# A change to a kernel

A Trainium2 kernel in raw Bass. Each change is traced through the code before it is run; then its result is given, and at the end why.

## The inputs

From the reference program:

~~~python
kernel_name = 'mk_xattn_seq_d1_seqx_r4_8c71c4'
~~~

The reference program's inputs, by name, type and shape:

~~~text
x: float32 [4, 512, 256]
ctx_1024: float32 [4, 1024, 256]
L0_xattn_sa_wq: float32 [256, 256]
L0_xattn_sa_bq: float32 [256]
L0_xattn_sa_wk: float32 [256, 256]
L0_xattn_sa_bk: float32 [256]
L0_xattn_sa_wv: float32 [256, 256]
L0_xattn_sa_bv: float32 [256]
L0_xattn_sa_wo: float32 [256, 256]
L0_xattn_sa_bo: float32 [256]
L0_xattn_ca_wq: float32 [256, 256]
L0_xattn_ca_bq: float32 [256]
L0_xattn_ca_wk: float32 [256, 256]
L0_xattn_ca_bk: float32 [256]
L0_xattn_ca_wv: float32 [256, 256]
L0_xattn_ca_bv: float32 [256]
L0_xattn_ca_wo: float32 [256, 256]
L0_xattn_ca_bo: float32 [256]
L0_xattn_ln1_g: float32 [256]
L0_xattn_ln1_b: float32 [256]
L0_xattn_ln2_g: float32 [256]
L0_xattn_ln2_b: float32 [256]
L0_xattn_ln3_g: float32 [256]
L0_xattn_ln3_b: float32 [256]
L0_xattn_router_w: float32 [256, 8]
L0_xattn_router_b: float32 [8]
L0_xattn_e_w1: float32 [8, 256, 1024]
L0_xattn_e_b1: float32 [8, 1024]
L0_xattn_e_w2: float32 [8, 1024, 256]
L0_xattn_e_b2: float32 [8, 256]
~~~

## The kernel

This version passes the check below. Parts that the changes do not touch are left out, as marked.

~~~python
import concourse.bass as bass
from concourse import mybir
from contextlib import ExitStack
F32 = mybir.dt.float32
BF16 = mybir.dt.bfloat16
I32 = mybir.dt.int32
U32 = mybir.dt.uint32
ACT = mybir.ActivationFunctionType
ALU = mybir.AluOpType
X = mybir.AxisListType.X
P = 128
B, S, SE, D = 4, 512, 1024, 256
H, HD = 16, 16
E, FF = 8, 1024
DC, FC = D // P, FF // P
QT, ET = S // P, SE // P
FT = 2
TT = B * QT
TOK = B * S
G = 4
UNITS = H // G
EPS = 1e-5
NEG = -1e30
SCALE = HD ** -0.5
PARTS = 3
Q_PART = [0, 0, 0, 1, 1, 2]
K_PART = [0, 1, 2, 0, 1, 0]
NG = len(Q_PART)
KR = NG * HD
KM = KR + PARTS
SLOT_TILES = TOK * 2 // P + E
VS, AS = 2, 3
PB = 3
VW = HD + 1
SPLITS = 10
AHEAD_ROWS = 4
CAP = TOK + P
ROW = D + 2
LAST_BATCH = TT - QT
EARLY = 2
EARLY_TILES = 4
EARLY_LEAST = 2
CHOICE, PLACING = 2 * QT + 4, 9
def chosen(b):
    return b * (CHOICE + PLACING) + CHOICE + (b == B - 1)
UNIT_LIST = [(b, 0, u) for b in range(2) for u in range(UNITS)]
# ... lines 47 to 51 left out
UNIT_NO = {unit: n for n, unit in enumerate(UNIT_LIST)}
def max_groups(kind):
    if kind:
        return [((j,), q, SE) for j in range(G) for q in range(QT)]
    return [((0, 1, 2, 3), 0, P), ((0, 1, 2, 3), 1, 2 * P)] + [((j, j + 1), q, (q + 1) * P) for q in (2, 3) for j in (0, 2)]
def score_groups(kind, kt):
    wide = 1 if kind or kt < 2 else 2 if kt == 2 else 4
    return [tuple(range(j, j + wide)) for j in range(0, G, wide)]
def key_tiles(kind):
    return ET if kind else QT
def closing_unit(b, s):
    if s < 4:
        return b, 0, 2 * (s % 2) + 1
    return b, 1, 2 * ((s - 4) // 2 if s < 8 else s - 8) + 1
STEPS = (
# ... lines 67 to 79 left out
def in_order():
    main, maxima = [], []
    for n, (b, kind, u) in enumerate(UNIT_LIST):
        for kt in range(key_tiles(kind)):
            groups = score_groups(kind, kt)
            for i, js in enumerate(groups):
                main.append(("score", n, kt, js, i == len(groups) - 1))
        for js, q, keys in max_groups(kind):
            maxima.append(("max", n, js, q, keys))
        maxima.append(("max_rows", n))
    weighs = [("weigh", n, kt) for n, (b, kind, u) in enumerate(UNIT_LIST) for kt in range(key_tiles(kind))]
# ... lines 91 to 106 left out
    order = [("load_x", 0), ("load_ctx", 0), ("load_res", 0), ("constants",), ("more_constants",)]
    at = dict.fromkeys(tracks, 0)
    for letter in STEPS:
        ev = tracks[letter][at[letter]]
        at[letter] += 1
        order.append(ev)
        k = ev[0]
# ... lines 114 to 125 left out
        elif k == "norm" and ev[2] == 0 and ev[1] + 1 < B:
            order.append(("add_bias", ev[1] + 1))
    assert all(at[letter] == len(track) for letter, track in tracks.items())
    rows, spread = [], []
    for ev in order:
        spread.append(ev)
# ... lines 132 to 135 left out
        if ev[0] == "place":
            rows += [("scatter", ev[1] * QT + t, k) for t in range(QT) for k in range(2)]
        if ev[0] == "weigh" and rows:
            spread.append(rows.pop(0))
    assert not rows
    order = spread
    for step, behind in ((("pads",), ("choose", B - 2)), (("first_row",), ("att_turn", B - 1, 1)), (("experts", 0), ("norm", B - 1, 1)), (("experts", 1), ("route", B - 1)),
# ... lines 143 to 145 left out
ORDER = in_order()
class Numbers:
# ... lines 148 to 173 left out
    def last_pv(self, b, kind, u):
        return self.pv[UNIT_NO[b, kind, u], key_tiles(kind) - 1]
    def last_max(self, n):
        js, q, keys = max_groups(UNIT_LIST[n][1])[-1]
        return self.v["max", n, js, q, keys]
NO = Numbers()
SPLIT_AT = [ev[1:] for ev in ORDER if ev[0] == "split"]
def decoder_layer(nc, a, out):
    ctx = ExitStack()
    with ctx:
        def sb(name, shape, dt=F32):
            return ctx.enter_context(nc.sbuf_tensor(name, shape, dt))
        def sem(name):
            return ctx.enter_context(nc.semaphore(name))
        slots_dram = nc.dram_tensor("slots_in", (E * CAP, ROW), F32).ap()
        y_dram = nc.dram_tensor("token_out", (3 * TOK + P, D), F32).ap()
# ... lines 190 to 199 left out
        before_b = sb("before_b", [P, P], BF16)
        ones_b = sb("ones_b", [P, P], BF16)
        logits = sb("logits", [P, TT, E])
        ident = sb("ident", [P, P])
        ident_b = sb("ident_b", [P, P], BF16)
        ln_gb = sb("ln_gb", [P, 6, D])
        stats = sb("stats", [P, QT, 6])
        mv = sb("mv", [P, QT, 2])
        rstd = sb("rstd", [P, QT])
        neg_half = sb("neg_half", [P, QT])
        router_b = sb("router_b", [P, E])
        v_slot = [ctx.enter_context(nc.psum_tensor(f"v_slot{i}", [P, 1024], F32)) for i in range(VS)]
        a_bank = [ctx.enter_context(nc.psum_tensor(f"a_bank{i}", [P, 512], F32)) for i in range(AS)]
        o_bank = ctx.enter_context(nc.psum_tensor("o_bank", [P, 512], F32))
        first_in, wv_in = sem("first_in"), sem("wv_in")
        bias_in, more_bias_in = sem("bias_in"), sem("more_bias_in")
        const_in = sem("const_in")
        cross_in = sem("cross_in")
        const_made = sem("const_made")
        const_cast = sem("const_cast")
        w_in = [sem("w_in0"), sem("w_in1")]
        route = sem("route")
        rank_full = sem("rank_full")
        slots_ready = sem("slots_ready")
        scattered = sem("scattered")
        xt_in, ctx_in, x_in = sem("xt_in"), sem("ctx_in"), sem("x_in")
        v_full, v_free = sem("v_full"), sem("v_free")
        a_full, a_free = sem("a_full"), sem("a_free")
        rest_done = sem("rest_done")
        middle_done = sem("middle_done")
        split_done = sem("split_done")
        stack_in = [sem(f"stack_in{s}") for s in range(SPLITS)]
        masked = sem("masked")
        maxp_step = sem("maxp_step")
        maxp_ready = sem("maxp_ready")
        max_in = [sem(f"max_in{i}") for i in range(AHEAD_ROWS)]
        pv_done = sem("pv_done")
        o_out = sem("o_out")
        recip_done = sem("recip_done")
        stats_done, mean_ready, eps_added, rstd_ready = sem("stats_done"), sem("mean_ready"), sem("eps_added"), sem("rstd_ready")
        y_ready = sem("y_ready")
        bias_added = sem("bias_added")
        centred, scaled = sem("centred"), sem("scaled")
        kept = sem("kept")
        passed = sem("passed")
        last_wo = sb("w_ca_wo", [P, DC, D])
        router_w = sb("w_router", [P, DC, E])
        bias = {n: sb("b_" + n, [P, DC]) for n in ("sa_bq", "sa_bk", "sa_bv", "ca_bq", "ca_bk", "ca_bv")}
        inputs = sb("inputs", [P, DC * (S + SE)])
        xt = inputs[:, 0:DC * S].rearrange("p (c t) -> p c t", c=DC)
        ctxt = inputs[:, DC * S:].rearrange("p (c t) -> p c t", c=DC)
        x_early = inputs[:, 0:(EARLY * EARLY_TILES + 2) * ROW].rearrange("p (g d) -> p g d", d=ROW)
        xres = sb("xres", [P, QT, D])
        y_cross = sb("y_cross", [P, QT, D])
        o_t = sb("o_t", [P, DC, S])
        y_self = sb("y_self", [P, QT, D])
        pad_rows = y_self[:, :, :].rearrange("p q d -> p (q d)")[:, 0:ROW]
        pad_i = sb("pad_i", [P, 1], I32)
        early_f = sb("early_f", [P, E])
        early_tiles_i = sb("early_tiles_i", [P, E], I32)
        early_first_i = sb("early_first_i", [P, EARLY + 1], I32)
        early_end_i = sb("early_end_i", [P, E], I32)
        expert_from = sb("expert_from", [P, E])
        from_i = sb("from_i", [P, E], I32)
        route_space = sb("route_space", [P, QT * (8 + 2 * E + 2 + 2 * E + E // 2 + E + 2)])
        b1 = sb("b1", [P, E * FC])
        gelu_warm = sb("gelu_warm", [P, 1])
        att_ctx = ExitStack()
        def sba(name, shape, dt=F32):
            return att_ctx.enter_context(nc.sbuf_tensor(name, shape, dt))
        w = {n: sba("w_" + n, [P, DC, D]) for n in ("sa_wq", "sa_wk", "sa_wv", "sa_wo", "ca_wq", "ca_wk", "ca_wv")}
        w["ca_wo"] = last_wo
        out_b = sba("out_b", [P, 2, D])
        mask_q = sba("mask_q", [P, P], BF16)
        parts = [sba(f"parts{i}", [P, PARTS, S], BF16) for i in range(2)]
        rest = [sba(f"rest{i}", [P, S]) for i in range(2)]
        self_stacks = [t[:, :, :].rearrange("p o n -> p (o n)").bitcast(BF16).rearrange("p (h t) -> p h t", h=H) for t in big]
        q_stack = [self_stacks[0], sba("q_stack_cross", [P, H, S], BF16)]
        k_stack = [self_stacks[1], sba("k_stack_cross", [P, H, SE], BF16)]
        v_ext = [sba("v_self", [P, QT, H * VW + HD]), sba("v_cross", [P, ET, H * VW + HD])]
        probs = [sba(f"probs{i}", [P, G, S]) for i in range(PB)]
        o_sb = [sba(f"o_sb{i}", [P, S]) for i in range(2)]
        y = [y_self, y_cross]
        max_q = [sba(f"max_q{i}", [P, G * QT]) for i in range(2)]
        max_r = sba("max_r", [P, G * QT])
        max_p = [sba(f"max_p{i}", [P, PARTS, G * QT], BF16) for i in range(2)]
        max_t = [sba(f"max_t{i}", [PARTS * G * QT, P], BF16) for i in range(2)]
        recip = sba("recip", [P, QT, G])
        def by_head(v):
            return v[:, :, 0:H * VW].rearrange("p t (h e) -> p t h e", e=VW)
        xt_d = a["xT"].rearrange("(c p) t -> p c t", p=P)
        ctx_d = a["ctxT"].rearrange("(c p) t -> p c t", p=P)
        x_d = a["x"].rearrange("(t p) d -> p t d", p=P)
        N_LOADS = 3 + 1 + 2 + 6 + 1
        def split_target(s):
            if s in (0, 1, 8, 9):
                return q_stack[s // 8], 8 * (s % 2), 0, Q_PART
            if s in (2, 3):
                return k_stack[0], 8 * (s % 2), 0, K_PART
            return k_stack[1], 8 * ((s - 4) // 2), S * (s % 2), K_PART
        def stacks_of(kind, u):
            return (u // 2, 2 + u // 2) if kind == 0 else (4 + 2 * (u // 2), 5 + 2 * (u // 2), 8 + u // 2)
        def projection(s):
            if s < 2:
                return "sa_wq", xt, "sa_bq", s, 0
            if s < 4:
                return "sa_wk", xt, "sa_bk", s - 2, 0
            if s < 8:
                return "ca_wk", ctxt, "ca_bk", (s - 4) // 2, S * (s % 2)
            return "ca_wq", o_t, "ca_bq", s - 8, 0
        def load_weights(sp, e, i):
            sp.dma_start(w1[i][:, :, :], a["e_w1"][bass.ds(e, 1)].rearrange("o (c p) n -> p (o c) n", p=P)).then_inc(w_in[i], 16)
            sp.dma_start(w2[i][:, :, :], a["e_w2"][bass.ds(e, 1)].rearrange("o (c p) n -> p (o c) n", p=P)).then_inc(w_in[i], 16)
        ONE_PAIR = float.fromhex("0x1.007f000000000p+0")
        def ones_rows(stack):
            return stack[KR:KM, :, :].rearrange("p h t -> p (h t)").bitcast(F32)
        class Routing:
            def __init__(self, space, t0, t1):
# ... lines 318 to 326 left out
                self.taken = self.take(n * E // 2).bitcast(BF16)
                self.slot = self.take(n * E).rearrange("p (e t) -> p e t", e=E)
                self.slot_i = self.take(2 * n).bitcast(U32).rearrange("p (k t) -> p k t", k=2)
            def take(self, n):
                self.used += n
                return self.space[:, self.used - n:self.used]
            def choose(self, step):
                t0, n, vec = self.t0, self.n, nc.vector
                step(*[vec.max(top_val[:, t0 + t, :], logits[:, t0 + t, :]) for t in range(n)], vec.memset(self.segment, 1.0))
                step(*[vec.max_index(self.top_idx[:, t, :], top_val[:, t0 + t, :], logits[:, t0 + t, :]) for t in range(n)])
                step(vec.tensor_copy(self.idx_f, self.top_idx[:, :, 0:2].rearrange("p t k -> p k t")))
                step(vec.tensor_tensor(self.one_hot, self.idx_f.unsqueeze(3).to_broadcast([P, 2, n, E]),
                                       expert_no[:, :].unsqueeze(1).unsqueeze(1).to_broadcast([P, 2, n, E]), ALU.is_equal))
                step(vec.tensor_tensor(self.taken, self.one_hot[:, 0].rearrange("p t e -> p (t e)"),
                                       self.one_hot[:, 1].rearrange("p t e -> p (t e)"), ALU.add))
            def rank(self, bank):
                m = self.n * E
                nc.tensor.matmul(bank[:, 0:m], before_b[:, :], self.taken, start=True, stop=True)
                return nc.tensor.matmul(bank[:, m:2 * m], ones_b[:, :], self.taken, start=True, stop=True)
            def place(self, step, bank):
                n, m, vec = self.n, self.n * E, nc.vector
                within, totals = (bank[:, i * m:(i + 1) * m].rearrange("p (t e) -> p e t", e=E) for i in range(2))
                step(vec.tensor_copy(self.total, totals), vec.memset(self.segment[:, :, 0:1], 0.0))
                step(vec.tensor_tensor_scan(out=self.running.rearrange("p e t -> p (e t)"), data0=self.segment.rearrange("p e t -> p (e t)"),
                                            data1=self.total.rearrange("p e t -> p (e t)"), initial=0.0, op0=ALU.mult, op1=ALU.add))
                step(vec.tensor_tensor(self.slot, self.running, self.total, ALU.subtract))
                step(vec.tensor_tensor(self.slot, self.slot, within, ALU.add))
                step(vec.tensor_tensor(self.slot, self.slot, expert_end[:, :].unsqueeze(2).to_broadcast([P, E, n]), ALU.add))
                step(vec.tensor_tensor(self.picked, self.one_hot, self.slot.rearrange("p e t -> p t e").unsqueeze(1).to_broadcast([P, 2, n, E]),
                                       ALU.mult),
                     vec.tensor_tensor(expert_end[:, :], expert_end[:, :], self.running[:, :, n - 1], ALU.add))
# ... lines 358 to 361 left out
        def route_at(b):
            return 512 if b == B - 1 else 0
        CASTS = 8
        PER_SPLIT = 16 * NG
        def attention_sync(sp):
# ... lines 367 to 377 left out
            for ev in ORDER:
# ... lines 379 to 396 left out
                elif k == "more_loads":
# ... lines 398 to 400 left out
                    for i, n in enumerate(("sa_bo", "ca_bo")):
                        sp.dma_start(out_b[:, i, :], a[n].rearrange("(o n) -> o n", o=1).to_broadcast([P, D])).then_inc(const_in, 16)
                    for i, n in enumerate(("ln1_g", "ln1_b", "ln2_g", "ln2_b", "ln3_g", "ln3_b")):
                        sp.dma_start(ln_gb[:, i, :], a[n].rearrange("(o n) -> o n", o=1).to_broadcast([P, D])).then_inc(const_in, 16)
                    sp.dma_start(b1[:, :], a["e_b1"]).then_inc(b1_in, 16)
                    sp.dma_start(router_b[:, :], a["router_b"].rearrange("(o n) -> o n", o=1).to_broadcast([P, E])).then_inc(const_in, 16)
                elif k == "rows_in":
                    n = ev[1]
# ... lines 409 to 429 left out
            for k in range(2):
                load_tile(sp, early, nc.s_assert_within(sp.snap(end + k), 0, EARLY * EARLY_TILES + 1,
                                                        skip_runtime_bounds_check_because="each of the first experts has at most EARLY_TILES"), 0)
            sp.wait_ge(v_free, NO.v["o_turn", len(UNIT_LIST) - 1] + 1)
            sp.dma_start(b2[:, :, :], a["e_b2"].rearrange("(o e) n -> o e n", o=1).to_broadcast([P, E, D])).then_inc(moe_const, 16)
        def attention_gpsimd(pool):
            def store_tile(flow, g):
                pool.wait_ge(flow.to_ready, g + 1)
                pool.wait_ge(flow.y_evac, g + 2)
                pool.sem_inc(passed, 1)
                pool.indirect_dma_start(out=y_dram, out_offset=bass.IndirectOffsetOnAxis(ap=to_i[:, 0:1], axis=0),
                                        in_=y_row[:, :], in_offset=None).then_inc(flow.y_stored, 16)
            for ev in ORDER:
# ... lines 443 to 458 left out
                elif k == "constants":
                    nc.gpsimd.memset(neg_half[:, :], -0.5).then_inc(const_made, 1)
                    nc.gpsimd.memset(ident[:, :], 0.0).then_inc(const_made, 1)
                    nc.gpsimd.memset(mask_q[:, :], 0.0).then_inc(const_made, 1)
                    nc.gpsimd.memset(before_b[:, :], 1.0).then_inc(const_made, 1)
                    nc.gpsimd.memset(ones_b[:, :], 1.0).then_inc(const_made, 1)
                    nc.gpsimd.iota(expert_i[:, :], [[1, E]], base=0, channel_multiplier=0).then_inc(const_made, 1)
                    nc.gpsimd.iota(token_i[:, :], [[P, TT]], base=0, channel_multiplier=1).then_inc(const_made, 1)
                    pool.wait_ge(const_made, 7)
                    nc.gpsimd.affine_select(out=ident[:, :], in_=ident[:, :], compare_op=ALU.not_equal, fill=1.0, base=0,
                                            pattern=[[-1, P]], channel_multiplier=1).then_inc(const_made, 1)
                    nc.gpsimd.affine_select(out=mask_q[:, :], in_=mask_q[:, :], compare_op=ALU.is_ge, fill=NEG, base=0,
                                            pattern=[[-1, P]], channel_multiplier=1).then_inc(const_made, 1)
                    nc.gpsimd.affine_select(out=before_b[:, :], in_=before_b[:, :], compare_op=ALU.is_gt, fill=0.0, base=0,
                                            pattern=[[1, P]], channel_multiplier=-1).then_inc(const_made, 1)
                elif k == "more_constants":
                    pool.wait_ge(const_made, 10)
                    nc.gpsimd.memset(ones_rows(k_stack[1]), ONE_PAIR).then_inc(const_made, 1)
                    pool.wait_ge(const_made, 11)
                    nc.gpsimd.memset(by_head(v_ext[1])[:, :, :, HD:VW], 1.0).then_inc(const_made, 1)
                    nc.gpsimd.memset(v_ext[1][:, :, H * VW:], 0.0).then_inc(const_made, 1)
                elif k == "pads":
                    pool.wait_ge(kept, NO.ln[B - 1, 0] + 1)
# ... lines 482 to 496 left out
                elif k == "mask":
                    n, kt = ev[1:]
                    pool.wait_ge(a_free, NO.a["score", n, kt, score_groups(0, kt)[-1], True] + 1)
                    diagonal = probs[NO.tile[n, kt] % PB][:, :, kt * P:(kt + 1) * P]
                    nc.gpsimd.affine_select(out=diagonal, in_=diagonal, compare_op=ALU.is_ge, fill=0.0, base=0,
# ... lines 502 to 517 left out
                elif k == "add_bias":
                    b = ev[1]
                    if b == 0:
                        pool.wait_ge(const_in, 16 * N_LOADS)
                    pool.wait_ge(x_in, 16 * (b + 1))
                    nc.gpsimd.tensor_tensor(xres[:, :, :], xres[:, :, :], out_b[:, 0:1, :].to_broadcast([P, QT, D]), ALU.add).then_inc(bias_added, 1)
                elif k == "stats":
                    m = NO.ln[ev[1:]]
                    pool.wait_ge(mean_ready, QT * (m + 1))
                    nc.gpsimd.tensor_scalar(rstd[:, :], mv[:, :, 1], EPS, None, ALU.add).then_inc(eps_added, 1)
                    pool.wait_ge(eps_added, m + 1)
                    nc.gpsimd.tensor_tensor(rstd[:, :], rstd[:, :], neg_half[:, :], ALU.pow).then_inc(rstd_ready, 1)
                elif k == "norm":
                    b, kind = ev[1:]
                    m = NO.ln[b, kind]
                    yk, dst = y[kind], x2_all[:, b * QT:(b + 1) * QT, 0:D]
                    gam, bet = (ln_gb[:, 2 * kind + i:2 * kind + i + 1, :].to_broadcast([P, QT, D]) for i in range(2))
                    pool.wait_ge(centred, QT * (m + 1))
                    nc.gpsimd.tensor_tensor(yk[:, :, :], yk[:, :, :], gam, ALU.mult).then_inc(scaled, 1)
                    pool.wait_ge(scaled, m + 1)
                    nc.gpsimd.tensor_tensor(yk[:, :, :], yk[:, :, :], bet, ALU.add).then_inc(y_ready, 1)
                    pool.wait_ge(y_ready, m + 1)
                    if kind:
                        nc.gpsimd.tensor_copy(dst, yk[:, :, :]).then_inc(kept, 1)
                    else:
                        nc.gpsimd.tensor_tensor(dst, yk[:, :, :], out_b[:, 1:2, :].to_broadcast([P, QT, D]), ALU.add).then_inc(kept, 1)
                elif k == "scatter":
                    t, kk = ev[1:]
                    b = t // QT
                    if t % QT == 0 and kk == 0:
                        pool.wait_ge(slots_ready, 2 * (b + 1))
                        pool.wait_ge(kept, NO.ln[b, 1] + 1)
                    pool.indirect_dma_start(out=slots_dram, out_offset=bass.IndirectOffsetOnAxis(ap=batch_rows[b].slot_i[:, kk, t % QT:t % QT + 1], axis=0),
                                            in_=x2_all[:, t, :], in_offset=None).then_inc(scattered, 16)
                elif k == "experts":
                    if ev[1] == 0:
                        pool.wait_ge(early_ready, 1)
                        pool.wait_ge(scattered, 16 * 2 * LAST_BATCH)
                    early_part(pool, ev[1], lambda g: store_tile(early, g))
                elif k == "rank":
                    late = batch_rows[B - 1]
                    pool.wait_ge(slots_ready, 2 * B)
                    pool.wait_ge(kept, NO.ln[B - 1, 1] + 1)
                    pool.wait_ge(early_pads_out, 16 * EARLY * EARLY_LEAST)
                    for t in range(TT - QT, TT):
                        for kk in range(2):
                            pool.indirect_dma_start(out=slots_dram, out_offset=bass.IndirectOffsetOnAxis(ap=late.slot_i[:, kk, t - late.t0:t - late.t0 + 1], axis=0),
                                                    in_=x2_all[:, t, :], in_offset=None).then_inc(scattered_late, 16)
        def attention_tensor(pe):
            pe.wait_ge(first_in, 32)
            def v_next(ev):
                n = NO.v[ev]
                if n >= VS:
                    pe.wait_ge(v_free, n - VS + 1)
                return v_slot[n % VS]
            def a_next(n):
                if n >= AS:
                    pe.wait_ge(a_free, n - AS + 1)
                return a_bank[n % AS]
            def transpose_y(kind, n):
                for ch in range(DC):
                    bank = a_next(n + ch)
                    for q in range(QT):
                        last = nc.tensor.transpose(bank[:, q * P:(q + 1) * P], y[kind][:, q, ch * P:(ch + 1) * P], ident[:, :])
                    last.then_inc(a_full, 1)
            for ev in ORDER:
                k = ev[0]
                if k == "split":
                    b, s = ev[1:]
                    wname, src, _, ch, t0 = projection(s)
                    if s < 4:
                        pe.wait_ge(xt_in, 16 * (b + 1))
                    elif s < 8:
                        pe.wait_ge(ctx_in, 16 * (b + 1))
                        if b == 0:
                            pe.wait_ge(cross_in, 32)
                    else:
                        if b == 0:
                            pe.wait_ge(const_in, 16 * N_LOADS)
                        pe.wait_ge(a_free, NO.a["norm_turn", b, 0] + DC)
                    bank = a_next(NO.a[ev])
                    for kk in range(DC):
                        last = nc.tensor.matmul(bank[:, :], w[wname][:, kk, ch * P:(ch + 1) * P], src[:, kk, t0:t0 + S],
                                                start=(kk == 0), stop=(kk == DC - 1))
                    last.then_inc(a_full, 1)
                elif k == "values":
                    b, kind, pair = ev[1:]
                    src, wname = (ctxt, "ca_wv") if kind else (xt, "sa_wv")
                    pe.wait_ge(ctx_in if kind else xt_in, 16 * (b + 1))
                    if kind == 0 and b == 0:
                        pe.wait_ge(wv_in, 16)
                    if kind and b == 0:
                        pe.wait_ge(cross_in, 32)
                    bank = a_next(NO.a[ev])
                    for i in range(2):
                        t = 2 * pair + i
                        for kk in range(DC):
                            last = nc.tensor.matmul(bank[:, i * D:(i + 1) * D], src[:, kk, t * P:(t + 1) * P], w[wname][:, kk, :],
                                                    start=(kk == 0), stop=(kk == DC - 1))
                    last.then_inc(a_full, 1)
                elif k == "max":
                    n, js, q, keys = ev[1:]
                    b, kind, u = UNIT_LIST[n]
                    if js[0] == 0 and q == 0:
                        for s in stacks_of(kind, u):
                            pe.wait_ge(stack_in[s], PER_SPLIT * (b + 1))
                        if kind == 0 and n == 0:
                            pe.wait_ge(const_made, 10)
                            pe.wait_ge(const_cast, 1)
                    slot = v_next(ev)
                    for i, j in enumerate(js):
                        lhs = q_stack[kind][0:KR, G * u + j, q * P:(q + 1) * P]
                        if kind:
                            for half in range(2):
                                last = nc.tensor.matmul(slot[:, half * S:(half + 1) * S], lhs, k_stack[1][0:KR, G * u + j, half * S:(half + 1) * S],
                                                        start=True, stop=True)
                        else:
                            at = i * (512 if keys > 2 * P else keys)
                            nc.tensor.matmul(slot[:, at:at + keys], lhs, k_stack[0][0:KR, G * u + j, 0:keys], start=True, stop=False)
                            last = nc.tensor.matmul(slot[:, at + keys - P:at + keys], ident_b[:, :], mask_q[:, :], start=False, stop=True)
                    last.then_inc(v_full, 1)
                elif k == "max_rows":
                    n = ev[1]
                    slot = v_next(ev)
                    pe.wait_ge(maxp_ready, n + 1)
                    nc.tensor.transpose(slot[0:PARTS * G * QT, 0:P // 2].bitcast(BF16), max_p[n % 2][:, :, :].rearrange("p j c -> p (j c)"),
                                        ident_b[:, :]).then_inc(v_full, 1)
                elif k == "score":
                    n, kt, js, last_of_tile = ev[1:]
                    b, kind, u = UNIT_LIST[n]
                    if kt == 0 and js[0] == 0:
                        pe.wait_ge(max_in[n % AHEAD_ROWS], 16 * (n // AHEAD_ROWS + 1))
                        if n == 0:
                            pe.wait_ge(const_cast, 4)
                        elif kind and b == 0 and u == 0:
                            pe.wait_ge(const_made, 13)
                    bank = a_next(NO.a[ev])
                    q0 = 0 if kind else kt * P
                    cols = S - q0
                    for i, j in enumerate(js):
                        lhs = k_stack[kind][0:KM, G * u + j, kt * P:(kt + 1) * P]
                        last = nc.tensor.matmul(bank[:, i * cols:(i + 1) * cols], lhs, q_stack[kind][0:KM, G * u + j, q0:S],
                                                start=True, stop=True)
                    last.then_inc(a_full, 1)
                elif k == "weigh":
                    n, kt = ev[1:]
                    b, kind, u = UNIT_LIST[n]
                    q0 = 0 if kind else kt * P
                    if kt == 0 and n:
                        pe.wait_ge(o_out, n)
                    js = score_groups(kind, kt)[-1]
                    pe.wait_ge(a_free, max(NO.a["score", n, kt, js, True], NO.a["values", b, kind, kt // 2]) + 1)
                    if not kind:
                        pe.wait_ge(masked, NO.masks[n, kt] + 1)
                    for j in range(G):
                        at = VW * (G * u + j)
                        last = nc.tensor.matmul(o_bank[32 * j:32 * (j + 1), q0:S], v_ext[kind][:, kt, at:at + 2 * HD],
                                                probs[NO.tile[n, kt] % PB][:, j, q0:S], start=(kt == 0), stop=(kt == key_tiles(kind) - 1))
                    last.then_inc(pv_done, 1)
                elif k == "o_turn":
                    n = ev[1]
                    slot = v_next(ev)
                    pe.wait_ge(o_out, n + 1)
                    for q in range(QT):
                        last = nc.tensor.transpose(slot[:, q * P:(q + 1) * P], o_sb[n % 2][:, q * P:(q + 1) * P], ident[:, :])
                    last.then_inc(v_full, 1)
                elif k == "att_turn":
                    b, kind = ev[1:]
                    pe.wait_ge(v_free, NO.v["o_turn", UNIT_NO[b, kind, UNITS - 1]] + 1)
                    transpose_y(kind, NO.a[ev])
                elif k == "out":
                    b, kind = ev[1:]
                    pe.wait_ge(a_free, NO.a["att_turn", b, kind] + DC)
                    if b == 0 and kind == 0:
                        pe.wait_ge(const_in, 16 * N_LOADS)
                    slot = v_next(ev)
                    for t in range(QT):
                        for kk in range(DC):
                            last = nc.tensor.matmul(slot[:, t * D:(t + 1) * D], o_t[:, kk, t * P:(t + 1) * P],
                                                    w["ca_wo" if kind else "sa_wo"][:, kk, :], start=(kk == 0), stop=(kk == DC - 1))
                    last.then_inc(v_full, 1)
                elif k == "norm_turn":
                    b, kind = ev[1:]
# ... lines 701 to 716 left out
                elif k == "place":
                    b = ev[1]
                    slot = v_next(ev)
                    pe.wait_ge(route, chosen(b))
                    batch_rows[b].rank(slot).then_inc(v_full, 1)
                elif k == "route":
                    b = ev[1]
                    pe.wait_ge(a_free, NO.a["norm_turn", b, 1] + DC)
                    slot = v_next(ev)[:, route_at(b):]
                    for q in range(QT):
                        for kk in range(DC):
                            last = nc.tensor.matmul(slot[:, q * E:(q + 1) * E], o_t[:, kk, q * P:(q + 1) * P], router_w[:, kk, :],
                                                    start=(kk == 0), stop=(kk == DC - 1))
                    last.then_inc(v_full, 1)
        def attention_scalar(sc):
            sc.wait_ge(bias_in, 32)
            nc.scalar.activation(gelu_warm[:, :], bias["sa_bq"][:, 0:1], ACT.Exp)
            others = [False]
            def other_biases():
                if not others[0]:
                    sc.wait_ge(more_bias_in, 64)
                    others[0] = True
            def to_o_t(n, bname=None):
                for ch in range(DC):
                    sc.wait_ge(a_full, n + ch + 1)
                    kw = {"bias": bias[bname][:, ch:ch + 1]} if bname else {}
                    nc.scalar.activation(o_t[:, ch, :], a_bank[(n + ch) % AS][:, :], ACT.Identity, **kw).then_inc(a_free, 1)
            for ev in ORDER:
                k = ev[0]
                if k == "split":
# ... lines 747 to 756 left out
                    sc.wait_ge(a_full, n + 1)
                    nc.scalar.activation(rest[i][:, :], a_bank[n % AS][:, :], ACT.Identity, bias=bias[bname][:, ch:ch + 1])
                    nc.scalar.activation(parts[i][:, 0, :], a_bank[n % AS][:, :], ACT.Identity, bias=bias[bname][:, ch:ch + 1]).then_inc(a_free, 1)
                elif k == "values":
                    b, kind, pair = ev[1:]
# ... lines 762 to 765 left out
                    nc.scalar.activation(by_head(v_ext[kind])[:, 2 * pair:2 * pair + 2, :, 0:HD],
                                         a_bank[n % AS][:, :].rearrange("p (t h d) -> p t h d", t=2, d=HD), ACT.Identity).then_inc(a_free, 1)
                elif k == "score":
                    n, kt, js, last_of_tile = ev[1:]
# ... lines 770 to 772 left out
                    if js[0] == 0 and tile >= PB:
                        sc.wait_ge(pv_done, tile - PB + 1)
                    at = NO.a[ev]
                    sc.wait_ge(a_full, at + 1)
                    nc.scalar.activation(probs[tile % PB][:, js[0]:js[-1] + 1, q0:S],
                                         a_bank[at % AS][:, 0:len(js) * (S - q0)].rearrange("p (j t) -> p j t", j=len(js)), ACT.Exp,
                                         scale=SCALE).then_inc(a_free, 1)
                elif k == "o_out":
# ... lines 781 to 784 left out
                    sc.wait_ge(pv_done, NO.last_pv(b, kind, u) + 1)
                    nc.scalar.activation(o_sb[n % 2][:, :], o_bank[:, :], ACT.Identity).then_inc(o_out, 1)
                elif k == "att_turn":
                    other_biases()
# ... lines 789 to 799 left out
        def attention_vector(dve):
            turned = 0
            routed = [0]
            def route_step(*instructions):
                for ins in instructions:
                    ins.then_inc(route, 1)
                    routed[0] += 1
                dve.wait_ge(route, routed[0])
            aligned = [0]
            def align_step(*instructions):
                for ins in instructions:
                    ins.then_inc(align, 1)
                    aligned[0] += 1
                dve.wait_ge(align, aligned[0])
            for ev in ORDER:
                k = ev[0]
                if k == "max":
                    n, js, q, keys = ev[1:]
                    kind = UNIT_LIST[n][1]
                    if n >= 2 and js[0] == 0 and q == 0:
                        dve.wait_ge(maxp_ready, n - 1)
                    dve.wait_ge(v_full, NO.v[ev] + 1)
                    slot = v_slot[NO.v[ev] % VS]
                    most = max_q[n % 2][:, :].rearrange("p (j q) -> p j q", q=QT)[:, js[0]:js[-1] + 1, q]
                    apart = 512 if P < keys // 2 < 512 else keys
                    rows = slot[:, 0:len(js) * apart].rearrange("p (j t) -> p j t", j=len(js))[:, :, 0:keys]
                    nc.vector.tensor_reduce(most, rows, X, ALU.max, negate=True).then_inc(v_free, 1)
                elif k == "max_rows":
                    n = ev[1]
# ... lines 829 to 832 left out
                elif k == "o_turn":
# ... lines 834 to 844 left out
                    nc.vector.tensor_tensor(y[kind][:, :, G * HD * u:G * HD * (u + 1)].rearrange("p q (h d) -> p q h d", d=HD),
                                            heads[:, :, :, 0:HD], recip[:, :, :].unsqueeze(3).to_broadcast([P, QT, G, HD]),
                                            ALU.mult).then_inc(v_free, 1)
                elif k == "out":
# ... lines 849 to 874 left out
                elif k == "constants":
                    dve.wait_ge(const_made, 8)
                    nc.vector.tensor_copy(ident_b[:, :], ident[:, :]).then_inc(const_cast, 1)
                    nc.vector.memset(ones_rows(k_stack[0]), ONE_PAIR).then_inc(const_cast, 1)
                    nc.vector.memset(by_head(v_ext[0])[:, :, :, HD:VW], 1.0).then_inc(const_cast, 1)
# ... lines 880 to 892 left out
                elif k == "place":
                    b = ev[1]
                    dve.wait_ge(v_full, NO.v[ev] + 1)
                    if b:
                        dve.wait_ge(scattered, 16 * 2 * QT * b)
                    last = batch_rows[b].place(route_step, v_slot[NO.v[ev] % VS])
                    last.then_inc(v_free, 1)
                    dve.wait_ge(v_free, NO.v[ev] + 1)
                    dve.sem_inc(slots_ready, 1)
# ... lines 902 to 936 left out
                elif k == "route":
                    b = ev[1]
                    dve.wait_ge(v_full, NO.v[ev] + 1)
                    nc.vector.tensor_tensor(logits[:, b * QT:(b + 1) * QT, :], v_slot[NO.v[ev] % VS][:, route_at(b):route_at(b) + QT * E].rearrange("p (q e) -> p q e", e=E),
                                            router_b[:, :].unsqueeze(1).to_broadcast([P, QT, E]), ALU.add).then_inc(v_free, 1)
                    if b == B - 1:
                        choose_last(dve)
# ... lines 944 to 988 left out
        class Flow:
            def __init__(self, name, rows, first, tiles, most_tiles, most):
                self.x_in, self.row_ready = sem(name + "_x_in"), sem(name + "_row_ready")
                self.t_full, self.xcol_ready = sem(name + "_t_full"), sem(name + "_xcol_ready")
                self.h_full, self.gelu_done = sem(name + "_h_full"), sem(name + "_gelu_done")
                self.y_full, self.y_evac, self.y_stored = sem(name + "_y_full"), sem(name + "_y_evac"), sem(name + "_y_stored")
                self.to_half, self.to_ready = sem(name + "_to_half"), sem(name + "_to_ready")
                self.rows, self.first, self.tiles, self.most_tiles, self.most = rows, first, tiles, most_tiles, most
        early = Flow("early", x_early, early_first_i, early_tiles_i, EARLY_TILES, EARLY * EARLY_TILES)
        main = Flow("main", x_slots, first_i, tiles_i, TOK // P, SLOT_TILES)
        HB = 4
        h_bank = [a_bank[0], a_bank[1], a_bank[2], o_bank]
        y_slot = v_slot[NO.v["out", B - 1, 1] % VS]
        t_slot = v_slot[(NO.v["out", B - 1, 1] + 1) % VS]
        assert NO.v["route", B - 1] == NO.v["out", B - 1, 1] + 1
        t_bank, y_bank, rank_bank = t_slot[:, 0:D], y_slot[:, 0:D], y_slot[:, 512:1024]
        LAST = E // 2 - 1
        mix_bank = [v_slot[0][:, 0:512], v_slot[0][:, 512:1024], v_slot[1][:, 0:512], v_slot[1][:, 512:1024],
                    a_bank[0][:, :], a_bank[1][:, :], a_bank[2][:, :], o_bank[:, :]]
        y_view = y_dram.rearrange("(t p) d -> p t d", p=P)
        def expert_tiles(eng, flow, e, body):
            first = eng.value_load(flow.first[0:1, bass.ds(e, 1)], min_val=0, max_val=flow.most)
            count = eng.value_load(flow.tiles[0:1, bass.ds(e, 1)], min_val=1, max_val=flow.most_tiles)
            with eng.Fori(0, count) as i:
                body(nc.s_assert_within(eng.snap(first + i), 0, flow.most - 1,
                                        skip_runtime_bounds_check_because="all experts' tiles together are at most so many"), i)
            return first + count
        def early_tiles(eng, e):
            return eng.value_load(early_tiles_i[0:1, e:e + 1], min_val=EARLY_LEAST, max_val=EARLY_TILES)
        def first_of_second(eng):
            return nc.s_assert_within(eng.snap(eng.value_load(early_first_i[0:1, 1:2], min_val=EARLY_LEAST, max_val=EARLY_TILES)), EARLY_LEAST, EARLY_TILES,
                                      skip_runtime_bounds_check_because="the first expert has at most EARLY_TILES")
        def early_count(eng):
            return eng.value_load(early_first_i[0:1, 1:2], min_val=EARLY_LEAST, max_val=EARLY_TILES) + early_tiles(eng, 1)
        def early_head(eng):
            return eng.value_load(early_first_i[0:1, 2:3], min_val=EARLY_LEAST - 1, max_val=EARLY_TILES - 1)
        def expert_of(part):
            return 0 if part < 2 else 1
        def early_part(eng, part, body):
            if part == 0:
                with eng.Fori(0, early_head(eng)) as i:
                    body(nc.s_assert_within(eng.snap(i), 0, EARLY_TILES - 2, skip_runtime_bounds_check_because="it has at most EARLY_TILES"))
            elif part == 1:
                body(nc.s_assert_within(eng.snap(early_head(eng)), EARLY_LEAST - 1, EARLY_TILES - 1,
                                        skip_runtime_bounds_check_because="it has at most EARLY_TILES"))
            else:
                first = eng.value_load(early_first_i[0:1, 1:2], min_val=EARLY_LEAST, max_val=EARLY_TILES)
                with eng.Fori(part - 2, early_tiles(eng, 1)) as i:
                    body(nc.s_assert_within(eng.snap(first + i), EARLY_LEAST, EARLY * EARLY_TILES - 1,
                                            skip_runtime_bounds_check_because="each of the first experts has at most EARLY_TILES"))
        def load_tile(sp, flow, g, row):
            sp.dma_start(flow.rows[:, bass.ds(g, 1), :].rearrange("p o d -> p (o d)"), slots_dram[bass.ds(row, P), :]).then_inc(flow.x_in, 16)
            sp.wait_ge(flow.x_in, g * 16 + 16)
            sp.sem_inc(passed, 1)
        def transpose_row(pe, flow, g):
            pe.wait_ge(flow.row_ready, g + 1)
            for c in range(DC):
                last = nc.tensor.transpose(t_bank[:, c * P:(c + 1) * P], x_row[:, c * P:(c + 1) * P], ident[:, :])
            last.then_inc(flow.t_full, 1)
        def multiply_tile(pe, flow, i, g):
            pe.wait_ge(flow.xcol_ready, g + 1)
            for f in range(FC):
                pe.wait_ge(flow.gelu_done, g * FC + f + 1)
                for c in range(DC):
                    last = nc.tensor.matmul(h_bank[f % HB][:, 0:P], w1[i][:, c, f * P:(f + 1) * P], x_col[:, c, :],
                                            start=(c == 0), stop=(c == DC - 1))
                last.then_inc(flow.h_full, 1)
            transpose_row(pe, flow, g + 1)
            pe.wait_ge(flow.y_evac, g + 1)
            for f in range(FC):
                pe.wait_ge(flow.gelu_done, g * FC + f + 1 + HB)
                last = nc.tensor.matmul(y_bank[:, 0:D], hidden[:, f, :], w2[i][:, f, :], start=(f == 0), stop=(f == FC - 1))
            last.then_inc(flow.y_full, 1)
        def activate_tile(sc, flow, e, g):
            for f in range(FC):
                sc.wait_ge(flow.h_full, g * FC + f + 1)
                nc.scalar.activation(hidden[:, f, :], h_bank[f % HB][:, 0:P], ACT.Gelu,
                                     bias=b1[:, bass.ds(e * FC + f, 1)]).then_inc(flow.gelu_done, 1)
        def copy_column(dve, flow, g):
            dve.wait_ge(flow.t_full, g + 1)
            nc.vector.tensor_copy(x_col[:, :, :], t_bank[:, 0:D].rearrange("p (c t) -> p c t", c=DC)).then_inc(flow.xcol_ready, 1)
        def copy_row(dve, flow, g):
            dve.wait_ge(flow.x_in, g * 16 + 16)
            dve.sem_inc(passed, 1)
            nc.vector.tensor_copy(x_row[:, :], flow.rows[:, bass.ds(g, 1), 0:D].rearrange("p o d -> p (o d)")).then_inc(flow.row_ready, 1)
        def finish_tile(dve, flow, e, g):
            copy_column(dve, flow, g + 1)
            copy_row(dve, flow, g + 2)
            if_second, token = (flow.rows[:, bass.ds(g, 1), c:c + 1].rearrange("p o d -> p (o d)") for c in (D + 1, D))
            dve.wait_ge(flow.y_stored, g * 16)
            dve.sem_inc(passed, 1)
# ... lines 1080 to 1087 left out
        def last_step(dve, *instructions):
            for ins in instructions:
                ins.then_inc(route, 1)
                routed_last[0] += 1
            dve.wait_ge(route, routed_last[0])
        def choose_last(dve):
            dve.wait_ge(v_free, NO.v["route", B - 1] + 1)
            last_step(dve, nc.vector.memset(ones_f[:, :], 1.0))
            batch_rows[B - 1].choose(lambda *ins: last_step(dve, *ins))
            assert routed_last[0] == chosen(B - 1)
        def place_last(dve):
            dve.wait_ge(rank_full, 1)
            dve.wait_ge(scattered, 16 * 2 * LAST_BATCH)
            batch_rows[B - 1].place(lambda *ins: last_step(dve, *ins), rank_bank).then_inc(slots_ready, 1)
            nc.vector.tensor_copy(end_i[:, :], expert_end[:, :]).then_inc(ends_ready, 1)
        def count_tiles(dve):
# ... lines 1104 to 1113 left out
            nc.vector.tensor_copy(first_i[:, :], first_f[:, :]).then_inc(counts_ready, 1)
            step(nc.vector.tensor_tensor(shifted[:, :, :], logits[:, :, :], top_val[:, :, 0:1].to_broadcast([P, TT, E]), ALU.subtract))
            nc.vector.tensor_tensor(second[:, :], top_val[:, :, 1], top_val[:, :, 0], ALU.subtract).then_inc(shift_ready, 1)
        block = ctx.enter_context(nc.Block())
# ... lines 1118 to 1127 left out
            def load_all(e):
                base = sp.value_load(from_i[0:1, bass.ds(e, 1)], min_val=0, max_val=(E - 1) * CAP + EARLY_TILES * P)
                return expert_tiles(sp, main, e, lambda g, i: load_tile(
                    sp, main, g, nc.s_assert_within(sp.snap(base + i * P), 0, E * CAP - P,
                                                    skip_runtime_bounds_check_because="an expert's rows and the padding behind them are at most CAP")))
# ... lines 1133 to 1160 left out
            def store_tile(g, i):
                pool.wait_ge(main.to_ready, g + 1)
                pool.wait_ge(main.y_evac, g + 2)
                pool.sem_inc(passed, 1)
                pool.indirect_dma_start(out=y_dram, out_offset=bass.IndirectOffsetOnAxis(ap=to_i[:, 0:1], axis=0),
                                        in_=y_row[:, :], in_offset=None).then_inc(main.y_stored, 16)
# ... lines 1167 to 1177 left out
        def _(pe):
# ... lines 1179 to 1187 left out
            for n in range(TT // FT):
                pe.wait_ge(mix_ready, 2 * FT * (n + 1))
                pe.wait_ge(got[n], 32)
                for i in range(FT):
# ... lines 1192 to 1195 left out
                    last = nc.tensor.matmul(bank, ident[:, :], x2_all[:, t, 0:D], start=False, stop=True)
                last.then_inc(mixed, 1)
        @block.scalar
        def _(sc):
# ... lines 1200 to 1212 left out
            for t in range(TT):
                for k in range(2):
                    nc.scalar.activation(mix[:, k, t, :], ident[:, :], ACT.Identity, scale=top_w[:, k, t:t + 1]).then_inc(mix_ready, 1)
            for n in range(TT // FT):
                sc.wait_ge(move_ready, n + 1)
# ... lines 1218 to 1238 left out
            def step(*instructions):
                for ins in instructions:
                    ins.then_inc(route, 1)
                    done[0] += 1
                dve.wait_ge(route, done[0])
# ... lines 1244 to 1253 left out
            def fstep(*instructions):
                for ins in instructions:
                    ins.then_inc(fin_step, 1)
                    fin[0] += 1
                dve.wait_ge(fin_step, fin[0])
            def moments(n):
                ts = range(n * FT, (n + 1) * FT)
                cols = slice(n * FT, (n + 1) * FT)
                dve.wait_ge(mixed, n + 1)
                fstep(*[nc.vector.bn_stats(fin_stats[:, t, :], mix_bank[n][:, (t % FT) * D:(t % FT + 1) * D]) for t in ts])
                fstep(*[nc.vector.bn_aggr(fin_mv[:, t, :], fin_stats[:, t, :]) for t in ts])
                nc.vector.tensor_scalar(fin_rstd[:, cols], fin_mv[:, cols, 1], EPS, None, ALU.add).then_inc(var_ready, 1)
            def stretch(n):
                x2 = x2_all[:, n * FT:(n + 1) * FT, 0:D]
                gam, bet = (ln_gb[:, i:i + 1, :].to_broadcast([P, FT, D]) for i in (4, 5))
                dve.wait_ge(normed, (n + 1) * FT)
                fstep(nc.vector.tensor_tensor(x2, x2, gam, ALU.mult))
                nc.vector.tensor_tensor(x2, x2, bet, ALU.add).then_inc(fin_ready, 1)
# ... lines 1272 to 1276 left out
_INS = ["x", "xT", "ctxT"] + [f"{k}_{n}" for k in ("sa", "ca") for n in ("wq", "bq", "wk", "bk", "wv", "bv", "wo", "bo")] + [
    "ln1_g", "ln1_b", "ln2_g", "ln2_b", "ln3_g", "ln3_b", "router_w", "router_b", "e_w1", "e_b1", "e_w2", "e_b2"]
def heads_last(v):
    return v.reshape(*v.shape[:-1], DC, P // HD, HD).swapaxes(-1, -2).reshape(v.shape)
def kernel(**inputs):
# ... lines 1282 to 1294 left out
    for name in _INS:
        v = _np.ascontiguousarray(given[name])
        arrays[f"in_{name}"] = v
        aps[name] = nc.dram_tensor(f"in_{name}", v.shape, _mybir.dt.from_np(v.dtype), kind="ExternalInput").ap()
    out = nc.dram_tensor("out", (TOK, D), _mybir.dt.float32, kind="ExternalOutput").ap()
# ... lines 1300 to 1303 left out
~~~

## The check

Each version is built for the chip and then run in the instruction-level simulator with its race detector on. The run must end, and the outputs must be finite and agree with the reference within bounds. A version can fail by a data race, a semaphore race, a deadlock, NaN or inf, wrong values, a read of memory that it has not written, or a refusal by the build. The simulator fills memory that was never written with NaN and refuses most reads of bytes that still belong to an earlier tile. The race detector takes semaphore waits and drains, with what follows from them, as order. Queue order serves between TensorE's matmuls and transposes, except in the row-tile case below; on another engine it does not order a compute instruction's write after an earlier compute instruction's read, whatever the distance. It also counts as data races, when nothing orders them, two engines on one PSUM bank and 32-partition quadrant, reads included; two matmuls from different row tiles of one tiling mode into one bank and quadrant; and two Pool instructions in which different Q7 cores both read or both write the same 16 partitions, the cores being counted from each operand's start partition. A wait on an engine's compute instruction covers its earlier compute instructions. Most reads of SBUF or PSUM bytes last written under another tensor's name are refused, padding included.

## Change 1, to the kernel above

~~~diff
--- before.py
+++ after.py
@@ -634,7 +634,8 @@
                         else:
                             at = i * (512 if keys > 2 * P else keys)
                             nc.tensor.matmul(slot[:, at:at + keys], lhs, k_stack[0][0:KR, G * u + j, 0:keys], start=True, stop=False)
-                            last = nc.tensor.matmul(slot[:, at + keys - P:at + keys], ident_b[:, :], mask_q[:, :], start=False, stop=True)
+                            g = 32 * (j % 4)
+                            last = nc.tensor.matmul(slot[:, at + keys - P:at + keys], ident[g:g + 32, :], ident[g:g + 32, :], start=False, stop=True)
                     last.then_inc(v_full, 1)
                 elif k == "max_rows":
                     n = ev[1]
~~~

### Trace

1. The diff has one hunk, in `attention_tensor`, event `max`, kind 0. The bf16 matmul of `ident_b` by `mask_q` into `slot[:, at + keys - P:at + keys]` becomes an fp32 matmul of `ident[g:g + 32, :]` by itself, with g = 32 * (j % 4). The target, `start=False`, `stop=True` and the `v_full` increment are kept.

2. Operand legality. Both operands are [32, 128] F32 in SBUF starting at partition 0, 32, 64 or 96. The output is [128, 128] F32 at PSUM partition 0. The Trainium skill's TensorE page allows those four start partitions as row tile positions, with the row taken from the operands. Both operands agree in dtype and start. For i = 3, q = 0 the columns are 384 to 512, inside one bank; for q = 1, i = 2 the columns are 640 to 768, inside the second bank. Legal.

3. Who writes `ident` before the first read? Pool memsets it among the first seven increments, then `affine_select` adds one, and two more selects give 10. At n = 0, q = 0, `pe.wait_ge(const_made, 10)` stands before the first group, so every select has finished. No later printed line writes `ident`, and `pe.wait_ge(const_cast, 1)` stays although `ident_b` is no longer needed here. This read is ordered.

4. Accumulation. For each j, the K = KR = 96 matmul with `start=True` clears the bank's bits, writes its columns and sets their bits. The small one with `start=False` then finds set bits on its last 128 columns and adds. The next j with `start=True` clears bits again, but j's group is already closed and its data stays. Nothing unwritten is read.

5. What is added? The product is 1 at (m, m) for m in g..g+31 and 0 elsewhere. The causal NEG on the diagonal tile is gone, so the maximum now also covers future keys of that tile, plus 1 on some diagonal entries. Is this a wrong value?

6. The maximum is reduced with `negate=True`, split into PARTS = 3 bf16 parts, transposed and, by `max_in`, put beside the stacks. The score matmul runs over KM = 99 rows, which adds the negated maximum to each score of a row, and `ACT.Exp` follows with SCALE 0.25. The causal zero is set separately by the `mask` event, `affine_select` on `probs` with `fill=0.0`. `weigh` waits for `masked`. The ones column of `v_ext` gives the denominator from those same probabilities, and `recip` divides. A row shift therefore cancels. Row 0 keeps only key 0, and its exponent becomes 0.25 * (s00 - larger maximum), for ordinary scores far from underflow of fp32. The DMA lines that carry the maxima are left out; their form is unchanged.

7. Row tiles. For q = 0, all four j write bank 0 of the slot and all quadrants. The K = 32 matmuls sit at rows 0, 32, 64, 96: one tiling mode, different row tiles, same bank and quadrants. The skill's PSUM page says such writes must not coincide. Does anything separate them?

8. The PE stream for q = 0 is: K96 j0, K32 row 0, K96 j1, K32 row 32, K96 j2, K32 row 64, K96 j3, K32 row 96. A K = 96 matmul needs the full-height mode and spans every row group concerned. So it is never a second row tile of the 32-row mode. The rule named in the check applies to pairs of one tiling mode; queue order serves row 0 to the full matmul and the full matmul to row 32. Through it the two small ones are ordered.

9. Middle trip, q = 1: j0 and j1 share bank 0, j2 and j3 bank 1, again with a full matmul between. For q = 2 and 3, js are (0, 1) and (2, 3), with `at` 0 or 512 when keys > 256, thus separate banks. Last of q = 3, j = 3 at row 96 writes columns 896 to 1024. Across groups the next opener is again K = 96, after `v_next` waits on `v_free`.

10. Is `tensor_reduce` held off every write? It waits for `v_full` NO.v + 1, attached to the last small matmul, behind which the chain of step 8 stands. DVE does not meet PE in the bank. Semaphore counts are unchanged, so no deadlock arises.

11. Weighing: the riskiest access is the K = 32 pair in one bank and quadrant from different row tiles; `nc.tensor.matmul(slot[:, at:at + keys], lhs, ...` at full height between them closes it, with some doubt whether the order is carried through that matmul. Lost masking in the maximum cancels in softmax. The forecast is a pass, with a data race as the alternative.

Verdict before the run: it passes the check (chance of passing: 64 in 100).

### Result

The version failed with a data race.

~~~text
PsumBankConflict: PSUM bank conflict (core 0): PE WRITE(v_slot0) and the earlier PE WRITE(v_slot0) both use PSUM bank 0, partitions 0-31, and nothing orders them: the earlier instruction is PE instruction #18 and engine PE is only synchronized with PE instructions through #8. PSUM collision: two Tensor Engine matmuls from different row tiles (stationary operands at SBUF partitions 0 and 32, tiling mode 32x128) write the same PSUM bank quadrant (partitions 0-127 and 0-127) without ordering. The PE array runs different row tiles of one tiling mode concurrently; on trn2 this is NRT error 1004 (PSUM_COLLISION) at 4 or more fp32 columns per matmul and silently wrong sums at 1-2 columns.
Prior Instruction I-2377 :  PE Matmult out=[dt.float32@v_slot0_set:[[1024, 128], [1, 128]]] in=[dt.float32@ident_set:[[128, 32], [1, 128]], dt.float32@ident_set:[[128, 32], [1, 128]]] start_tensor_calc=False stop_tensor_calc=True tile_size=(32, 128) tile_position=(0, 0) 
Current Instruction I-2379 :  PE Matmult out=[dt.float32@v_slot0_set+128:[[1024, 128], [1, 128]]] in=[dt.float32@ident_set+4096:[[128, 32], [1, 128]], dt.float32@ident_set+4096:[[128, 32], [1, 128]]] start_tensor_calc=False stop_tensor_calc=True tile_size=(32, 128) tile_position=(32, 0) 
~~~

## Trying a fix

The message pairs I-2377, the K = 32 matmul of j = 0 at row tile 0, with I-2379, that of j = 1 at row tile 32 (`ident` offset 4096 = 32 * 128), into columns from 0 and from 128 of `v_slot0`, bank 0. Step 8 counted on the K = 96 matmul between them to carry queue order; the result shows that it does not. PE is synchronized only through #8, and the earlier write is #18. `g = 32 * (j % 4)` set this off: at q = 0 four heads share a bank, at q = 1 two heads share each. A repair must give all small matmuls of one slot filling one row tile. Taking g from q does so and still uses four tiles; a wait between heads would add a semaphore. No other printed PE write in attention uses differing row tiles.

~~~diff
--- before.py
+++ after.py
@@ -635,5 +635,5 @@
                             at = i * (512 if keys > 2 * P else keys)
                             nc.tensor.matmul(slot[:, at:at + keys], lhs, k_stack[0][0:KR, G * u + j, 0:keys], start=True, stop=False)
-                            g = 32 * (j % 4)
+                            g = 32 * q
                             last = nc.tensor.matmul(slot[:, at + keys - P:at + keys], ident[g:g + 32, :], ident[g:g + 32, :], start=False, stop=True)
                     last.then_inc(v_full, 1)
~~~

Each `max` event has one q, so its small matmuls share a row tile. When another q reuses the slot, `v_next` waits on `v_free`, whose reduction waited on `v_full` behind the earlier writes. Operands stay legal at 0, 32, 64 and 96, and no count changes. The remaining risk is in values: the maximum includes future keys and an added 1. That shift cancels in the softmax unless exponents become extreme, which is unlikely; a pass is expected. Chance of passing: 86 in 100.

The patched version passed the check.

The run confirms that `g = 32 * q` passes the check, values included; the patched version was not run on a chip. It cures the fault: all small matmuls of a `max` event share one row tile, and slot reuse is ordered by `v_free`. It gives up the rotation of row tiles by head. Another place to mend is after each small matmul, with a completion wait before the next, so one shared row tile is a sufficient repair and not, as the try's "must" says, a required one.

## Why change 1 failed

The deciding rule comes from the check: TensorE queue order does not serve between matmuls from different row tiles of one tiling mode that write one PSUM bank and quadrant, and only a semaphore wait or a drain, with what follows from it, does. Before the change the second matmul took `ident_b[:, :], mask_q[:, :]`, a full K = 128 product starting at partition 0, so there was no pair of quarter row tiles and queue order was enough.

On a chip such pairs were measured to raise error 1004 at this width. Whether the full-height matmul in between keeps these two apart is not settled by any skill page and was not run, so harm is unclear.

The trace in hindsight. Step 8 went wrong. It found the exact pair, then closed it with "queue order serves row 0 to the full matmul and the full matmul to row 32. Through it the two small ones are ordered." That assumes order passes through an unwaited matmul. The printed loop `for i, j in enumerate(js)` holds no wait, and its only increment, `last.then_inc(v_full, 1)`, comes after all four heads, so nothing that the check counts as order stands between j = 0 and j = 1.

Step 9 reuses the same argument for q = 1, where j0 and j1 share bank 0 and j2 and j3 share bank 1; the same rule covers those pairs, though the message names only one at q = 0. Step 10 cites the same chain, but its conclusion stands without it: `v_full` is incremented by the last matmul of the group, and a wait on an engine's compute instruction covers its earlier compute instructions. The softmax argument of step 6 agrees with the pass of the patched version, which still leaves the mask out of the maximum.

To carry over. When a change makes matmuls start at different SBUF partitions 0, 32, 64 or 96, list the pairs of one tiling mode that write one PSUM bank and quadrant and require one shared row tile, a completion wait or drain between them, or separate banks or quadrants. Do not count a full-height matmul queued between them as that order.
